# A change to a kernel

A Trainium2 kernel in raw Bass. Each change is traced through the code before it is run; then its result is given, and at the end why.

## The inputs

From the reference program:

~~~python
kernel_name = 'mk_xattn_ffn_d1_seqx_r4_db1f3e'
~~~

The reference program's inputs, by name, type and shape:

~~~text
x: float32 [32, 112, 512]
ctx_2048: float32 [32, 375, 512]
L0_xattn_q_w: float32 [512, 512]
L0_xattn_q_b: float32 [512]
L0_xattn_k_w: float32 [512, 512]
L0_xattn_k_b: float32 [512]
L0_xattn_v_w: float32 [512, 512]
L0_xattn_v_b: float32 [512]
L0_xattn_k_img_w: float32 [512, 512]
L0_xattn_k_img_b: float32 [512]
L0_xattn_v_img_w: float32 [512, 512]
L0_xattn_v_img_b: float32 [512]
L0_xattn_o_w: float32 [512, 512]
L0_xattn_o_b: float32 [512]
L0_xattn_norm_q_w: float32 [512]
L0_xattn_norm_k_w: float32 [512]
L0_xattn_norm_k_img_w: float32 [512]
L0_ffn_w_router: float32 [512]
L0_ffn_wq: float32 [512, 2048]
L0_ffn_bq: float32 [2048]
L0_ffn_wk: float32 [512, 1024]
L0_ffn_bk: float32 [1024]
L0_ffn_wv: float32 [512, 1024]
L0_ffn_bv: float32 [1024]
L0_ffn_wo: float32 [2048, 512]
L0_ffn_w_gate: float32 [512, 2048]
L0_ffn_w_up: float32 [512, 2048]
L0_ffn_w_down: float32 [2048, 512]
L0_ffn_ln1_w: float32 [512]
L0_ffn_ln2_w: float32 [512]
~~~

## The kernel

This version passes the check below. Parts that the changes do not touch are left out, as marked.

~~~python
from contextlib import ExitStack
import concourse.bass as bass
from concourse import mybir
ACT = mybir.ActivationFunctionType
ALU = mybir.AluOpType
AX = mybir.AxisListType
F32 = mybir.dt.float32
F32R = mybir.dt.float32r
BF16 = mybir.dt.bfloat16
B, L, D = 32, 112, 512
IMG, CTX = 257, 375
TXT = CTX - IMG
NH, HD = 16, 32
P = 128
KC = D // P
# ... lines 16 to 30 left out
S = B * TOPK
# ... lines 32 to 49 left out
def build(nc, t, out):
    with ExitStack() as ctx:
# ... lines 52 to 143 left out
        score_now = p1("score_now", [L, 1])
# ... lines 145 to 160 left out
        before = p1("before", [L, B])
# ... lines 162 to 256 left out
        b0_full, b0_done, b1_full, b1_done = sem("b0_full"), sem("b0_done"), sem("b1_full"), sem("b1_done")
# ... lines 258 to 272 left out
        score_ready, out_ready = sem("score_ready"), sem("out_ready")
        xh_stored, out_stored, score_turned = sem("xh_stored"), sem("out_stored"), sem("score_turned")
# ... lines 275 to 277 left out
        rank_step, rank_done, chosen_ready, before_full, hot_ready = sem("rank_step"), sem("rank_done"), sem("chosen_ready"), sem("before_full"), sem("hot_ready")
# ... lines 279 to 281 left out
        hT_full, hT_ready = sem("hT_full"), sem("hT_ready")
# ... lines 283 to 300 left out
        def key_slot(n, k):
            if k == 2:
                return b1_full, b1_done, bank1, 3 * n - 1 if not isinstance(n, int) or n else 0
            return b0_full, b0_done, bank0, 4 * n + k // 2
        def value_slot(n, k):
            if k == 1:
                return b1_full, b1_done, bank1, 3 * n if not isinstance(n, int) or n else 1
            return b0_full, b0_done, bank0, 4 * n + 2 + k // 2
# ... lines 309 to 318 left out
        PIECES = 2 * len(W)
        PIECE_AT = {5 * j // 2: j + 2 for j in range(PIECES - 2)}
# ... lines 321 to 327 left out
        def _(sp):
# ... lines 329 to 354 left out
            def pre():
# ... lines 356 to 370 left out
                for k in range(NT + 2):
# ... lines 372 to 375 left out
                    if k in PIECE_AT:
                        sp.wait_ge(piece_hi, 2 * PIECE_AT[k] - 2)
                        sp.wait_ge(piece_lo, PIECE_AT[k] - 1)
                        load_piece(PIECE_AT[k])
# ... lines 380 to 454 left out
        def _(pool):
# ... lines 456 to 493 left out
            def pre():
# ... lines 495 to 497 left out
                nc.gpsimd.affine_select(out=ident[:], in_=ident[:], compare_op=ALU.not_equal, fill=1.0, base=0,
                                        pattern=[[-1, P]], channel_multiplier=1)
                nc.gpsimd.affine_select(out=later[:], in_=later[:], compare_op=ALU.is_ge, fill=0.0, base=-1,
# ... lines 501 to 515 left out
                for k in range(NT + 1):
# ... lines 517 to 527 left out
                    if k == 25:
# ... lines 529 to 532 left out
                        nc.gpsimd.affine_select(out=causal[:], in_=causal[:], compare_op=ALU.is_ge, fill=MASKED, base=0,
                                                pattern=[[-1, L]], channel_multiplier=1)
                        nc.gpsimd.affine_select(out=ident_bf[:], in_=ident_bf[:], compare_op=ALU.not_equal, fill=1.0, base=0,
# ... lines 536 to 568 left out
                                             bass.IndirectOffsetOnAxis(ap=tok[:, c:c + 1], axis=0)).then_inc(gathered[c], 16)
            def token_roots(cols, turn):
                pool.wait_ge(sums_ready, cols.stop)
                nc.gpsimd.tensor_scalar(sums[:, cols], sums[:, cols], 1.0 / D, RMS_EPS, ALU.mult, ALU.add).then_inc(root_ready, 1)
                pool.wait_ge(root_ready, turn)
                nc.gpsimd.tensor_tensor(rstd[:, cols], sums[:, cols], neg_half[0:L].to_broadcast([L, cols.stop - cols.start]), ALU.pow).then_inc(rstd_ready, 1)
            def value_weights_lo(half, part):
                pool.wait_ge(w_hi_done, half + 1)
                at = (slice(None), slice(2 * part, 2 * part + 2), slice(512 * half, 512 * half + 512))
                return nc.gpsimd.tensor_tensor(wv_lo[at], wv[at], wv_hi[at].bitcast(F32), ALU.subtract)
            def last(i, p):
                pool.wait_ge(tok_ready, 1)
                pool.wait_ge(xh_stored, 16 * EARLY_B)
                pool.wait_ge(scaled, 3 * i + 3)
                pool.wait_ge(k_tail_done, i + 1)
                for c in range(EARLY):
                    gather(c)
                pool.wait_ge(oT_lo_done, i)
                value_weights_lo(0, 0)
                value_weights_lo(0, 1).then_inc(w_lo_done, 1)
                normalise_h(p)
                token_roots(slice(0, EARLY), 1)
                output(p)
                pool.wait_ge(xres_loaded, 16 * i + 16)
                nc.gpsimd.tensor_tensor(x_last[:], x_last[:], out_bias[:], ALU.add).then_inc(xres_ready, 1)
                pool.wait_ge(oT_lo_done, i + KC)
                value_weights_lo(1, 0)
                value_weights_lo(1, 1).then_inc(w_lo_done, 1)
            over_batches(pool, pre, body, last)
            def weights_lo(h):
                pool.wait_ge(w_hi_done, h + 3)
                w, lo, hi = head_weights(h)
                nc.gpsimd.tensor_tensor(lo, w, hi.bitcast(F32), ALU.subtract).then_inc(w_lo_done, 1)
            normalise_h(B - 1)
            output(B - 1)
            weights_lo(0)
            pool.wait_ge(tok_ready, 2)
            pool.wait_ge(xh_stored, 16 * B)
            gather(EARLY)
            weights_lo(1)
            token_roots(slice(EARLY, NC), 2)
            pool.wait_ge(normed_ready, NC)
            weights_lo(2)
            weights_lo(3)
            def rotate(t_):
                pool.wait_ge(head_read, t_ + 1)
                h = HEADS[t_]
                dst = qT[:, h, :] if h < FH else kT[:, h - FH, :]
                nc.gpsimd.tensor_tensor(dst, dst, rotated_half(t_), ALU.add).then_inc(head_ready, 1)
            for t_ in range(NHEAD):
                if t_ + 4 < NHEAD:
                    weights_lo(t_ + 4)
                rotate(t_)
            for h in range(FH):
                pool.wait_ge(w_hi_done, FH + FKV + 2 + h + 1)
                nc.gpsimd.tensor_tensor(wo_lo[:, h, :], wo[:, h, :], wo_hi[:, h % 2].bitcast(F32), ALU.subtract).then_inc(w_lo_done, 1)
            def half_rest(j, e):
                pool.wait_ge(gate_up_hi_done, 2 * j + e + 1)
                w, lo = ((w_gate, w_gate_lo), (w_up, w_up_lo))[e]
                cols = slice(j * P, (j + 1) * P)
                nc.gpsimd.tensor_tensor(lo[:, :, cols], w[:, :, cols], gate_up_hi[:, j % 3, e].bitcast(F32), ALU.subtract).then_inc(gate_up_lo_done, 1)
            def gate_up_rest(j):
                half_rest(j, 0)
# ... lines 632 to 643 stand in the diff
                    gate_up_rest(j + 2)
                pool.wait_ge(down_hi_done, j + 1)
                nc.gpsimd.tensor_tensor(w_down_lo[:, j, :], w_down[:, j, :], down_hi[:, j % 4].bitcast(F32), ALU.subtract).then_inc(down_lo_done, 1)
                if 3 <= j < 3 + KC:
                    pool.wait_ge(row_ready, 2)
                    pool.wait_ge(mid_squared, KC)
                    nc.gpsimd.tensor_tensor(mid_raw[:, j - 3, :], mid_raw[:, j - 3, :], root_row[:], ALU.mult).then_inc(mid_scaled, 1)
            for c in range(NC):
                pool.wait_ge(final_ready, c + 1)
                nc.gpsimd.indirect_dma_start(out.rearrange("b l d -> (b l) d"), bass.IndirectOffsetOnAxis(ap=tok[:, c:c + 1], axis=0),
                                             keep[:, c], None).then_inc(scattered, 16)
            pool.wait_ge(scattered, 16 * NC)
        @block.scalar
        def _(act):
            def split_ctx(n, part):
                cols = CTX_PARTS[part]
                if part == 0:
                    act.wait_ge(ctx_loaded, 16 * n + 16)
                nc.scalar.activation(ctx_hi[:, :, cols], ctx_raw[:, :, cols], ACT.Copy).then_inc(ctx_hi_done, 1)
            def x_hi(t_):
                act.wait_ge(x_loaded[t_ % 4], 32 * (t_ // 4) + 32 if t_ else 16)
                if t_ >= 2:
                    act.wait_ge(qp_full, t_ - 1)
                nc.scalar.activation(xT_hi[t_ % 2][:], xc[t_ % 4], ACT.Copy).then_inc(xT_hi_done, 1)
            def q_squares(t_):
                act.wait_ge(qp_done, t_ + 1)
                if t_:
                    act.wait_ge(q_sq_done, t_)
                nc.scalar.activation(sq_junk[:], q_row[t_ % 2][:], ACT.Square, scale=D ** -0.5, accum_out=tile_sq[:, t_:t_ + 1]).then_inc(q_sq_done, 1)
            def q_scale(t_):
                act.wait_ge(q_inv, t_ + 1)
                nc.scalar.activation(q_row[t_ % 2][:, 0:D], q_row[t_ % 2][:, 0:D], ACT.Copy, scale=tile_inv[:, t_:t_ + 1]).then_inc(q_scaled, 1)
            def q_copy(t_):
                act.wait_ge(q_turn_full, t_ + 1)
                if t_ >= 2:
                    act.wait_ge(q_stored[t_ % 2], 16 * (t_ // 2))
                nc.scalar.activation(q_turned[t_ % 2][:], ps[:, 2 + t_ % 2, :].rearrange("p (c l) -> p c l", c=KC), ACT.Copy).then_inc(q_copied, 1)
            def squares(n, k):
                rows = TOK_ROWS[k]
                _, done, _, slot = key_slot(n, k)
                act.wait_ge(done, slot + 1)
                if isinstance(n, int) and n == 0 and k == 1:
                    act.wait_ge(q_sq_done, NT)
                else:
                    act.wait_ge(sq_done, 3 * n + k - 1)
                nc.scalar.activation(sq_junk[0:rows], proj[0:rows, k - 1, :], ACT.Square, scale=D ** -0.5,
                                     accum_out=sq_sum[0:rows, k:k + 1]).then_inc(sq_done, 1)
            def split_kq(n):
                act.wait_ge(q_loaded, 16 * n + 16)
                nc.scalar.activation(q_hi[:], q_all[:], ACT.Copy)
                for k in range(1, 4):
                    rows = TOK_ROWS[k]
                    cols = slice(KEY_AT[k], KEY_AT[k] + rows)
                    k_turned = ps[:, 2 + k, 0:KC * rows].rearrange("p (c l) -> p c l", c=KC)
                    act.wait_ge(turned, 3 * n + k)
                    nc.scalar.activation(k_hi[:, :, cols], k_turned, ACT.Copy)
                    last = nc.scalar.activation(k_all[:, :, cols], k_turned, ACT.Copy)
                last.then_inc(kq_done, 1)
            def turn_top(i, e):
                act.wait_ge(top_full, 2 * i + e + 1)
                nc.scalar.activation(topT[e][:], ps[:, 7, e * L:(e + 1) * L], ACT.Copy).then_inc(topT_ready, 1)
            def exps(i, g):
                act.wait_ge(st_full, 4 * i + g + 1)
                if g >= 2:
                    act.wait_ge(pv_full, 4 * i + g - 1)
                nc.scalar.activation(prob[0:CHUNK_C, g % 2, 0, :].rearrange("p (j q) -> p j q", j=GH),
                                     ps[0:CHUNK_C, 2:6, 0:L], ACT.Exp).then_inc(exp_done, 1)
                nc.scalar.activation(prob[:, g % 2, 1:3, :].rearrange("p c (j q) -> p j c q", j=GH),
                                     ps[:, 2:6, L:3 * L].rearrange("p j (c q) -> p j c q", c=2), ACT.Exp).then_inc(exp_done, 1)
            def value_image(n, k):
                full, done, bank, slot = value_slot(n, k)
                dst = (v_a, v_b)[k]
                act.wait_ge(full, slot + 1)
                if not isinstance(n, int) or n:
                    act.wait_ge(pv_full, 4 * n)
                nc.scalar.activation(dst[:], bank, ACT.Copy).then_inc(done, 1)
            def value_text(i):
                act.wait_ge(b0_full, 4 * i + 4)
                nc.scalar.activation(v_txt[0:TXT], bank0[0:TXT], ACT.Copy).then_inc(b0_done, 1)
            def o_hi(i):
                act.wait_ge(pv_done, 4 * i + 4)
                nc.scalar.activation(oT_hi[:], oT, ACT.Copy).then_inc(oT_hi_done, 1)
            def pre():
                def query_piece(c):
                    act.wait_ge(centred, c + 1)
                    nc.scalar.activation(w_hi["q"][:, c, :], stage[:, c // 2, D * (c % 2):D * (c % 2) + D], ACT.Copy).then_inc(piece_hi, 1)
                def piece(j):
                    act.wait_ge(piece_loaded[j % 2], 16 * (j // 2) + 16)
                    nc.scalar.activation(w_hi[W[j // 2]][:, 2 * (j % 2):2 * (j % 2) + 2, :],
                                         stage[:, j % 2, :].rearrange("p (c o) -> p c o", c=2), ACT.Copy).then_inc(piece_hi, 2)
                by_segment = pick_rows[:].rearrange("p (g s) -> p g s", s=2)
                x_hi(0)
                for c in range(KC):
                    query_piece(c)
                act.wait_ge(consts_ready, 1)
                for k in range(NT + 1):
                    if k + 1 < NT:
                        x_hi(k + 1)
                    if k:
# ... lines 743 to 752 stand in the diff
                        nc.scalar.activation(pick_c[:, :, TXT:CHUNK_C], by_segment[:, :, 1:2], ACT.Copy)
                    if k == 14:
                        nc.scalar.activation(pick_img[:], by_segment[:, :, 1:2].to_broadcast([P, NG, P]), ACT.Copy).then_inc(pick_ready, 1)
                    if k == 18:
                        act.wait_ge(tails_loaded, 16)
                        nc.scalar.activation(k_tail_hi[:], ctx_tail, ACT.Copy).then_inc(tail_split, 1)
                    if k in (22, 24):
                        split_ctx(0, k // 2 - 11)
                squares(0, 1)
                q_copy(NT - 1)
                squares(0, 2)
                squares(0, 3)
                act.wait_ge(pro_done, 1)
                act.wait_ge(sq_done, 3)
                nc.scalar.activation(sq_junk[0:B, 0:D], tail_proj, ACT.Square, scale=D ** -0.5, accum_out=sq_sum[0:B, 4:5]).then_inc(tail_step, 1)
                act.wait_ge(consts_ready, 3)
                split_kq(0)
                value_image(0, 0)
            def body(i, n, m, p):
                value_image(i, 1)
                if p is not None:
                    o_hi(p)
                else:
                    act.wait_ge(consts_ready, 3)
                value_text(i)
                split_ctx(n, 0)
                split_ctx(n, 1)
                turn_top(i, 0)
                squares(n, 1)
                turn_top(i, 1)
                exps(i, 0)
                squares(n, 2)
                exps(i, 1)
                squares(n, 3)
                exps(i, 2)
                exps(i, 3)
                split_kq(n)
                value_image(n, 0)
            def o_hi_part(i, g):
                act.wait_ge(pv_done, 4 * i + g + 1)
                nc.scalar.activation(oT_hi[:, g], oT[:, g], ACT.Copy).then_inc(oT_hi_done, 1)
            def value_weights_hi(half):
                act.wait_ge(ring_loaded[0], 16)
                cols = slice(512 * half, 512 * half + 512)
                nc.scalar.activation(wv_hi[:, :, cols], wv[:, :, cols], ACT.Copy).then_inc(w_hi_done, 1)
            def token_squares(c):
                act.wait_ge(gathered[c], 16)
                if c:
                    act.wait_ge(sums_ready, c)
                nc.scalar.activation(tok_junk[:], xh_sel[:, c, 1], ACT.Square, accum_out=sums[:, c:c + 1]).then_inc(sums_ready, 1)
            def token_normed(c):
                nc.scalar.activation(normed[:, c], xh_sel[:, c, 1], ACT.Copy, scale=rstd[:, c:c + 1]).then_inc(normed_ready, 1)
            def hT_early(kc):
                act.wait_ge(hT_full, kc + 1)
                at = FH + FKV + kc
                nc.scalar.activation(hT_hi[:, kc, 0:EARLY * L], ps[:, 2 + kc, 0:EARLY * L], ACT.Copy, scale=fvec[:, at:at + 1]).then_inc(hT_hi_done, 1)
            def last(i, p):
                value_image(i, 1)
                o_hi(p)
                value_weights_hi(0)
                value_weights_hi(1)
                token_squares(0)
                turn_top(i, 0)
                turn_top(i, 1)
                token_squares(1)
                exps(i, 0)
                value_text(i)
                token_squares(2)
                exps(i, 1)
                exps(i, 2)
                o_hi_part(i, 0)
                act.wait_ge(rstd_ready, 1)
                token_normed(0)
                exps(i, 3)
                o_hi_part(i, 1)
# ... lines 828 to 838 stand in the diff
                if t_ == 0:
                    act.wait_ge(b1_full, o_slot(B - 1) + 1)
                if t_ >= 4:
                    act.wait_ge(head_full, t_ - 3)
                w, _, hi = head_weights(t_)
                nc.scalar.activation(hi, w, ACT.Copy).then_inc(w_hi_done, 1)
            for h in range(4):
                weights_hi(h)
            act.wait_ge(rope_full, 2)
            for k, table in enumerate((cos, sin)):
                nc.scalar.activation(table[:], ps[:, 6 + k, 0:S], ACT.Copy).then_inc(rope_ready, 1)
            for k, table in enumerate((cos_k, sin_k)):
                nc.scalar.activation(table[:], ps[:, 6 + k, 0:S], ACT.Copy, scale=FSCALE).then_inc(rope_ready, 1)
            for kc in range(KC):
                at = FH + FKV + kc
                act.wait_ge(hT_full, KC + 2 * (kc // 2) + 2)
                nc.scalar.activation(hT_hi[:, kc, EARLY * L:S], ps[:, kc // 2, L * (kc % 2):L * (kc % 2 + 1)], ACT.Copy,
                                     scale=fvec[:, at:at + 1]).then_inc(hT_hi_done, 1)
            for h in range(4, FH + FKV):
                weights_hi(h)
            act.wait_ge(val_ready, 2 * NC)
            act.wait_ge(ring_loaded[2], 16)
            def turn_evac(k):
                c = k % NC
                act.wait_ge(pT_full, k + 1)
                h = k // NC
                if c == 0 and h >= 2:
                    act.wait_ge(attn_full, h - 1)
                nc.scalar.activation(probT[h % 2][:, 0:c + 1, c * L:(c + 1) * L],
                                     ps[0:L, 6, 0:(c + 1) * L].rearrange("t (b q) -> t b q", b=c + 1), ACT.Copy).then_inc(pT_ready, 1)
            def attn_rounded(h):
                act.wait_ge(attn_full, h + 1)
                nc.scalar.activation(attn_hi[:, h, :], ps[:, 7, 0:S], ACT.Copy).then_inc(attn_hi_done, 1)
            def gate_up_rounded(j):
                if j >= 3:
                    act.wait_ge(mlp_full, j - 2)
                for e, w in enumerate((w_gate, w_up)):
                    nc.scalar.activation(gate_up_hi[:, j % 3, e], w[:, :, j * P:(j + 1) * P], ACT.Copy).then_inc(gate_up_hi_done, 1)
            def wo_rounded(h):
                if h == FH // 2:
                    act.wait_ge(ring_loaded[2], 32)
                if h >= 2:
                    act.wait_ge(o_step, h - 1)
                nc.scalar.activation(wo_hi[:, h % 2], wo[:, h, :], ACT.Copy).then_inc(w_hi_done, 1)
            def hidden_rounded(j):
                act.wait_ge(hid_ready, j + 1)
                if j >= 3:
                    act.wait_ge(down_step, j - 2)
                nc.scalar.activation(m_hi[:, j % 3, :], m_prod[:, j % 2, :], ACT.Copy).then_inc(m_hi_done, 1)
            for k in range(FH * NC + LAG + 2):
                if k % NC == 0 and k >= 2 * NC:
                    attn_rounded(k // NC - 2)
                if LAG <= k < FH * NC + LAG:
                    turn_evac(k - LAG)
                if k < FH * NC:
                    c = k % NC
                    n_keys = (c + 1) * L
                    act.wait_ge(top_ready, k + 1)
                    if k < AMONG:
                        act.wait_ge(head_ready, NHEAD - 2 * AMONG + k + 1)
                    if k > LAG:
                        act.wait_ge(pT_full, k - LAG)
                    nc.scalar.activation(prob2[:, k % (LAG + 1), 0:n_keys], ps[0:L, 4 + k % 2, 0:n_keys], ACT.Exp, bias=neg_top[:, c:c + 1],
# ... lines 902 to 941 left out
        def _(dve):
# ... lines 943 to 984 left out
            def normalise(i, g):
                dve.wait_ge(pv_full, 4 * i + g + 1)
                bank = ps[:, 6 + g % 2, 0:4 * L].rearrange("p (k q) -> p k q", k=4)
                nc.vector.reciprocal(rec[:], bank[:, 2:4]).then_inc(norm_step, 1)
                dve.wait_ge(norm_step, 8 * i + 2 * g + 1)
                nc.vector.tensor_tensor(o_two[:], bank[:, 0:2], rec[:], ALU.mult).then_inc(norm_step, 1)
                dve.wait_ge(norm_step, 8 * i + 2 * g + 2)
                if g == 0 and (not isinstance(i, int) or i):
                    dve.wait_ge(oT_lo_done, i)
                nc.vector.scalar_tensor_tensor(oT[:, g], o_two[:, 0], v_bias[:, g:g + 1], o_two[:, 1], ALU.add, ALU.add).then_inc(pv_done, 1)
# ... lines 995 to 1007 left out
            def ranks(q):
                dve.wait_ge(score_turned, q + 1)
                score_row = ps[0:L, 7, 2 * L:3 * L]
                nc.vector.scalar_tensor_tensor(equal, score_row, score_now[:], later[:], ALU.is_equal, ALU.mult).then_inc(rank_step, 1)
                dve.wait_ge(rank_step, q + 1)
                nc.vector.scalar_tensor_tensor(equal, score_row, score_now[:], equal, ALU.is_ge, ALU.subtract,
                                               accum_out=rank[:, bass.ds(q, 1)]).then_inc(rank_done, 1)
# ... lines 1015 to 1019 left out
            def pre():
                def piece(j):
                    dve.wait_ge(piece_hi, 2 * j + 2)
                    c2 = slice(2 * (j % 2), 2 * (j % 2) + 2)
                    nc.vector.tensor_tensor(w_lo[W[j // 2]][:, c2, :], stage[:, j % 2, :].rearrange("p (c o) -> p c o", c=2),
                                            w_hi[W[j // 2]][:, c2, :].bitcast(F32), ALU.subtract).then_inc(piece_lo, 1)
# ... lines 1026 to 1032 left out
                piece(0)
                piece(1)
# ... lines 1035 to 1041 left out
                for k in range(1, NT):
# ... lines 1043 to 1046 left out
                    if k - 4 in PIECE_AT:
                        piece(PIECE_AT[k - 4])
# ... lines 1049 to 1083 left out
            def choose(rows, turn):
                dve.wait_ge(rank_done, rows.stop)
# ... lines 1086 to 1093 left out
                                        slot_far[:].unsqueeze(1).to_broadcast(many), ALU.is_equal).then_inc(hot_ready, 1)
            def tokens(chunks, turn):
                dve.wait_ge(tok_full, turn)
                nc.vector.tensor_tensor(tok[:, chunks], ps[0:L, RANK_BANK[turn], B + chunks.start:B + chunks.stop], token_base[:, chunks], ALU.add).then_inc(tok_ready, 1)
            def body(i, n, m, p):
                group_max(i, 0)
                if m is None:
                    dve.wait_ge(topk_loaded, 16 * 3)
                    choose(slice(0, EARLY_B), 1)
                if p is not None:
                    o_rest(p)
                group_max(i, 1)
                if p is not None:
                    add_residual(p)
                group_max(i, 2)
                if p is None:
                    dve.wait_ge(pro_full, 2)
                    nc.vector.tensor_copy(v_tail, ps[0:B, 6, :]).then_inc(pro_done, 1)
                if p is not None:
                    ln2(p)
                if m is None:
                    place(slice(0, EARLY_B), 1)
                group_max(i, 3)
                add_bias(n, 1)
                if p is not None:
                    score(p)
                add_bias(n, 2)
                if m is None:
                    tokens(slice(0, EARLY), 1)
                scale_k(n, 1)
                add_tail(i, 0)
                add_bias(n, 3)
                scale_k(n, 2)
                if p is not None:
                    ranks(p)
                normalise(i, 0)
                add_tail(i, 1)
                scale_k(n, 3)
                normalise(i, 1)
                add_tail(i, 2)
                add_tail(i, 3)
                normalise(i, 2)
                tail_keys(n)
                normalise(i, 3)
            def o_rest_part(i, g):
                dve.wait_ge(oT_hi_done, i + g + 1)
                nc.vector.tensor_tensor(oT_lo[:, g], oT[:, g], oT_hi[:, g].bitcast(F32), ALU.subtract).then_inc(oT_lo_done, 1)
            def hT_rest(kc):
                at = FH + FKV + kc
                dve.wait_ge(hT_hi_done, kc + 1)
                nc.vector.scalar_tensor_tensor(hT_lo[:, kc, 0:EARLY * L], ps[:, 2 + kc, 0:EARLY * L], fvec[:, at:at + 1],
                                               hT_hi[:, kc, 0:EARLY * L].bitcast(F32), ALU.mult, ALU.subtract).then_inc(hT_ready, 1)
            def last(i, p):
                group_max(i, 0)
                o_rest(p)
                group_max(i, 1)
                group_max(i, 2)
                add_residual(p)
                group_max(i, 3)
                ln2(p)
                score(p)
                normalise(i, 0)
                normalise(i, 1)
# ... lines 1157 to 1167 stand in the diff
            dve.wait_ge(b1_full, o_slot(B - 1) + 1)
            dve.wait_ge(xres_ready, B)
            dve.wait_ge(xh_stored, 16 * (B - 1))
            dve.wait_ge(out_ready, B - 1)
            nc.vector.tensor_tensor(xh[:, 0], bank1[0:L], x_last[:], ALU.add).then_inc(b1_done, 1)
# ... lines 1173 to 1178 stand in the diff
                dve.wait_ge(val_full, m + 1)
                nc.vector.tensor_tensor(vals[:, c, cols], ps[0:L, 2 + m % 4, :], bv_row[:, cols], ALU.add).then_inc(val_ready, 1)
            dve.wait_ge(fvec_loaded, 32)
            score(B - 1)
            add_value_bias(0)
            ranks(B - 1)
            choose(slice(EARLY_B, B), 2)
            place(slice(EARLY_B, B), 2)
            tokens(slice(EARLY, NC), 2)
            add_value_bias(1)
            add_value_bias(2)
# ... lines 1190 to 1198 stand in the diff
                dve.wait_ge(hT_hi_done, KC + 2 * (kc // 2) + 2)
                nc.vector.scalar_tensor_tensor(hT_lo[:, kc, EARLY * L:S], ps[:, kc // 2, L * (kc % 2):L * (kc % 2 + 1)], fvec[:, at:at + 1],
                                               hT_hi[:, kc, EARLY * L:S].bitcast(F32), ALU.mult, ALU.subtract).then_inc(hT_ready, 1)
            for m in range(5, 2 * NC):
                add_value_bias(m)
            dve.wait_ge(rope_ready, 4)
            dve.wait_ge(out_stored, 16 * B + 16)
            def rope(t_, parts=range(3)):
                if 0 in parts:
                    dve.wait_ge(head_full, t_ + 1)
                    if t_ >= 4:
                        dve.wait_ge(head_ready, t_ - 3 if t_ < NHEAD - AMONG else t_ - 1)
                h = HEADS[t_]
                head, bias = ps[:, t_ % 2, 0:S], fvec[:, h:h + 1]
                dst = qT[:, h, :] if h < FH else kT[:, h - FH, :]
                c_, s_ = (cos, sin) if h < FH else (cos_k, sin_k)
                r = rotated_half(t_)
                if 0 in parts:
                    nc.vector.scalar_tensor_tensor(r[0:HALF], head[HALF:P], bias[HALF:P], s_[HALF:P], ALU.add, ALU.mult)
                if 1 in parts:
                    nc.vector.scalar_tensor_tensor(r[HALF:P], head[0:HALF], bias[0:HALF], s_[0:HALF], ALU.add, ALU.mult)
                if 2 in parts:
                    nc.vector.scalar_tensor_tensor(dst, head, bias, c_[:], ALU.add, ALU.mult).then_inc(head_read, 1)
            for t_ in range(NHEAD - AMONG):
                rope(t_)
            def scale_probs(k):
                c = k % NC
                dve.wait_ge(prob_ready, k + 1)
                nc.vector.reciprocal(prob_sum[:, c:c + 1], prob_sum[:, c:c + 1]).then_inc(inv_ready, 1)
                dve.wait_ge(inv_ready, k + 1)
                part = prob2[:, k % (LAG + 1), 0:(c + 1) * L]
                nc.vector.tensor_scalar(part, part, prob_sum[:, c:c + 1], None, ALU.mult).then_inc(prob_scaled, 1)
            for k in range(FH * NC + LAG + 3):
                c = k % NC
                if k < FH * NC:
                    dve.wait_ge(att_full, k + 1)
                    nc.vector.tensor_reduce(neg_top[:, c:c + 1], ps[0:L, 4 + k % 2, 0:(c + 1) * L], AX.X, ALU.max, negate=True).then_inc(top_ready, 1)
                if 1 <= k <= FH * NC:
                    scale_probs(k - 1)
                if k < 2:
                    rope(NHEAD - AMONG + k)
                elif k < 8:
                    rope(NHEAD - 2 + (k - 2) // 3, range((k - 2) % 3, (k - 2) % 3 + 1))
                if 2 * NC <= k < 6 * NC and c == 2:
                    e = k // NC - 2
                    if e:
                        dve.wait_ge(gate_step, e)
                    else:
                        dve.wait_ge(head_read, FH + FKV)
                    nc.vector.scalar_tensor_tensor(gate_junk[:], xh_sel[:, e, 1], 1.0, wr[:], ALU.mult, ALU.mult,
                                                   accum_out=sel_score[:, e:e + 1]).then_inc(gate_step, 1)
                if k == 26:
                    dve.wait_ge(gate_exp, 1)
                    nc.vector.tensor_scalar(gate_e[:], gate_e[:], 1.0, None, ALU.add).then_inc(gate_step, 1)
                if k == 27:
                    dve.wait_ge(gate_step, NC + 1)
                    nc.vector.reciprocal(gate[:], gate_e[:]).then_inc(gate_step, 1)
                if k == 28:
                    dve.wait_ge(gate_step, NC + 2)
                    nc.vector.tensor_scalar(gate_e[:], gate[:], -1.0, 1.0, ALU.mult, ALU.add).then_inc(gate_step, 1)
                if 7 * NC <= k < 11 * NC and c == 3:
                    e = k // NC - 7
                    if e == 0:
# ... lines 1262 to 1320 left out
        def _(pe):
# ... lines 1322 to 1432 left out
            def weighted_values(i, g, n):
                pe.wait_ge(exp_done, 8 * i + 2 * g + 2)
                if g == 0:
                    pe.wait_ge(vtail_loaded, 16 * i + 16)
                    pe.wait_ge(b0_done, 4 * i + 4)
# ... lines 1438 to 1496 left out
            def body(i, n, m, p):
# ... lines 1498 to 1511 left out
                scores(i, 3)
                keys(n, 1)
                if m is None:
                    find_tokens(range(EARLY), 1)
                turn_top(i, 1)
                scores_T(i, 0)
                keys(n, 2)
                if p is not None:
                    pe.wait_ge(topT_ready, 2 * i + 2)
                    turn_score(p)
                scores_T(i, 1)
                if m is None:
                    pe.wait_ge(tok_ready, 1)
                weighted_values(i, 0, n)
                values(n, 0, range(0, 2))
                scores_T(i, 2)
                if p is not None:
                    pe.wait_ge(rank_done, i)
                weighted_values(i, 1, n)
                scores_T(i, 3)
                values(n, 0, range(2, 4))
                weighted_values(i, 2, n)
                weighted_values(i, 3, n)
                for k in range(1, 4):
                    turn(n, k)
                values(n, 1)
            def output_part(i, g):
                if g == 0:
                    pe.wait_ge(b1_done, o_slot(i))
                pe.wait_ge(oT_lo_done, i + g + 1)
                made = project(bank1[0:L], oT_hi, oT_lo, slice(0, L), "o", range(g, g + 1))
                if g == KC - 1:
                    made.then_inc(b1_full, 1)
            def fill(bank, turns):
                for _ in range(turns):
                    nc.tensor.transpose(ps[:, bank, 0:P], ident[:], ident[:])
            def last(i, p):
                scores(i, 0)
                values(i, 2, range(0, 2))
                scores(i, 1)
                output(p, range(0, 2))
                scores(i, 2)
                pe.wait_ge(pv_done, 4 * i)
                turn_top(i, 0)
                output(p, range(2, 4))
                scores(i, 3)
                values(i, 2, range(2, 4))
                turn_top(i, 1)
                scores_T(i, 0)
                pe.wait_ge(b1_done, o_slot(p) + 1)
                fill(1, 10)
                scores_T(i, 1)
                weighted_values(i, 0, None)
                scores_T(i, 2)
                weighted_values(i, 1, None)
                scores_T(i, 3)
                weighted_values(i, 2, None)
                weighted_values(i, 3, None)
                output_part(i, 0)
                output_part(i, 1)
                pe.wait_ge(normed_ready, EARLY)
                for kc in range(KC):
                    for c in range(EARLY):
# ... lines 1575 to 1582 stand in the diff
            over_batches(pe, pre, body, last)
            def value_tile(m, chunks=range(KC)):
                half, c = VALUE_TILES[m]
                if 0 in chunks:
                    pe.wait_ge(w_lo_done, half + 1)
                    if m >= 4:
                        pe.wait_ge(val_ready, m - 3)
                cols, w_cols = slice(c * L, (c + 1) * L), slice(512 * half, 512 * half + 512)
                for kc in chunks:
                    if m in (0, 2 * EARLY):
                        pe.wait_ge(hT_ready, KC * (m > 0) + kc + 1)
                    made = mm3(ps[0:L, 2 + m % 4, :], hT_hi[:, kc, cols], hT_lo[:, kc, cols], wv_hi[:, kc, w_cols], wv_lo[:, kc, w_cols],
                               kc == 0, kc == KC - 1)
                if KC - 1 in chunks:
# ... lines 1597 to 1622 stand in the diff
            def project_head(t_):
                pe.wait_ge(w_lo_done, t_ + 3)
                if t_ >= 2:
                    pe.wait_ge(head_read, t_ - 1)
                _, lo, hi = head_weights(t_)
                for kc in range(KC):
                    made = mm3(ps[:, t_ % 2, 0:S], hi[:, kc, :], lo[:, kc, :], hT_hi[:, kc, :], hT_lo[:, kc, :], kc == 0, kc == KC - 1)
                made.then_inc(head_full, 1)
            for t_ in range(NHEAD - AMONG):
                project_head(t_)
            pe.wait_ge(val_ready, 2 * NC)
            def att(k):
                h, c = k // NC, k % NC
                if c == 0:
                    pe.wait_ge(head_ready, FKV + h + 1)
                if k >= 2:
                    pe.wait_ge(prob_ready, k - 1)
                o_ = ps[0:L, 4 + k % 2, 0:(c + 1) * L]
                nc.tensor.matmul(o_, qT[:, h, c * L:(c + 1) * L], kT[:, h // 2, 0:(c + 1) * L], start=True, stop=False)
                nc.tensor.matmul(o_[:, c * L:(c + 1) * L], ident_bf[:], causal[:], start=False, stop=True).then_inc(att_full, 1)
            def turn_probs(k):
                c = k % NC
                pe.wait_ge(prob_scaled, k + 1)
                if k:
                    pe.wait_ge(pT_ready, k)
                for b in range(c + 1):
                    last = nc.tensor.transpose(ps[0:L, 6, b * L:(b + 1) * L], prob2[:, k % (LAG + 1), b * L:(b + 1) * L], ident[0:L, 0:L])
                last.then_inc(pT_full, 1)
            def weigh(h):
                pe.wait_ge(pT_ready, NC * h + NC)
                if h:
                    pe.wait_ge(attn_ready, h)
                for b in range(NC):
                    last = nc.tensor.matmul(ps[:, 7, b * L:S], vals[:, b, (h // 2) * FD:(h // 2 + 1) * FD], probT[h % 2][:, b, b * L:S],
                                            start=b == 0, stop=b == NC - 1)
                last.then_inc(attn_full, 1)
            def output_T(h, chunks=range(KC)):
                if 0 in chunks:
                    pe.wait_ge(attn_ready, h + 1)
                    pe.wait_ge(w_lo_done, FH + FKV + 2 + h + 1)
                    if h == 0:
                        pe.wait_ge(head_read, NHEAD)
                for kc in chunks:
                    cols = slice(kc * P, (kc + 1) * P)
                    last = mm3(ps[:, kc, 0:S], wo_hi[:, h % 2, cols], wo_lo[:, h, cols], attn_hi[:, h, :], attn_lo[:, h % 2], h == 0, h == FH - 1)
                    if h == 0:
                        for c in range(NC):
                            last = nc.tensor.matmul(ps[:, kc, c * L:(c + 1) * L], xh_sel[:, c, 1, cols], ident[0:L, 0:L], start=False, stop=False)
                    if h == FH - 1:
                        last.then_inc(mid_full, 1)
                if h < FH - 1 and KC - 1 in chunks:
                    last.then_inc(o_step, 1)
            pe.wait_ge(consts2, 2)
            for k in range(FH * NC):
                if k % NC == 0 and k >= 2 * NC:
                    weigh(k // NC - 2)
                att(k)
                if k < AMONG:
                    project_head(NHEAD - AMONG + k)
                if k >= LAG:
                    turn_probs(k - LAG)
                if k % NC == 2 and 2 * NC <= k < FH * NC - NC:
                    output_T(k // NC - 2)
                elif k == FH * NC - 2:
                    output_T(FH - 3, first)
# ... lines 1688 to 1693 left out
            output_T(FH - 2, first)
            weigh(FH - 1)
            output_T(FH - 2, second)
# ... lines 1697 to 1800 left out
~~~

## The check

Each version is built for the chip and then run in the instruction-level simulator with its race detector on. The run must end, and the outputs must be finite and agree with the reference within bounds. A version can fail by a data race, a semaphore race, a deadlock, NaN or inf, wrong values, a read of memory that it has not written, or a refusal by the build. The simulator fills memory that was never written with NaN and refuses most reads of bytes that still belong to an earlier tile.

## Change 1, to the kernel above

~~~diff
--- before.py
+++ after.py
@@ -632,12 +632,11 @@
                 half_rest(j, 1)
             gate_up_rest(0)
             gate_up_rest(1)
-            half_rest(2, 0)
             pool.wait_ge(sums_ready, NC + 1)
             nc.gpsimd.tensor_tensor(rstd[:], sums[:], neg_half[0:L].to_broadcast([L, NC]), ALU.pow).then_inc(rstd_ready, 1)
             pool.wait_ge(rstd_ready, 3)
             nc.gpsimd.tensor_tensor(sums[:], sums[:], pos_half[0:L].to_broadcast([L, NC]), ALU.pow).then_inc(root_ready, 1)
-            half_rest(2, 1)
+            gate_up_rest(2)
             pool.wait_ge(silu_step, 1)
             for j in range(FC):
                 if 0 < j < FC - 2:
@@ -743,10 +742,10 @@
                         q_squares(k - 1)
                     if k >= 2:
                         q_copy(k - 2)
+                    if k - 3 in PIECE_AT:
+                        piece(PIECE_AT[k - 3])
                     if k:
                         q_scale(k - 1)
-                    if k - 3 in PIECE_AT:
-                        piece(PIECE_AT[k - 3])
                     if k == 12:
                         act.wait_ge(pick_loaded, 16)
                         nc.scalar.activation(pick_c[:, :, 0:TXT], by_segment[:, :, 0:1].to_broadcast([P, NG, TXT]), ACT.Copy)
@@ -828,11 +827,11 @@
                 token_normed(1)
                 token_normed(2)
                 act.wait_ge(fvec_loaded, 16)
+                o_hi_part(i, 2)
                 hT_early(0)
-                o_hi_part(i, 2)
+                o_hi_part(i, 3)
                 for kc in range(1, KC):
                     hT_early(kc)
-                o_hi_part(i, 3)
             over_batches(act, pre, body, last)
             def weights_hi(t_):
                 act.wait_ge(*((ring_loaded[1], 16) if t_ < FKV else (ring_loaded[0], 32)))
@@ -1157,11 +1156,11 @@
                 o_rest_part(i, 0)
                 o_rest_part(i, 1)
                 normalise(i, 2)
+                normalise(i, 3)
                 o_rest_part(i, 2)
-                normalise(i, 3)
                 o_rest_part(i, 3)
-                ranks(p)
                 dve.wait_ge(fvec_loaded, 16)
+                dve.wait_ge(hT_full, KC)
                 hT_rest(0)
                 hT_rest(1)
             over_batches(dve, pre, body, last)
@@ -1173,6 +1172,7 @@
             ln2(B - 1)
             hT_rest(2)
             hT_rest(3)
+            ranks(B - 2)
             def add_value_bias(m):
                 half, c = VALUE_TILES[m]
                 cols = slice(512 * half, 512 * half + 512)
@@ -1190,9 +1190,9 @@
             dve.wait_ge(gathered[EARLY], 16)
             nc.vector.scalar_tensor_tensor(normed_last[:], xh_sel[:, EARLY, 1], 1.0, xh_sel[:, EARLY, 1], ALU.mult, ALU.mult,
                                            accum_out=sums[:, EARLY:NC]).then_inc(sums_ready, 1)
-            add_value_bias(3)
             dve.wait_ge(rstd_ready, 2)
             nc.vector.tensor_scalar(normed_last[:], xh_sel[:, EARLY, 1], rstd[:, EARLY:NC], None, ALU.mult).then_inc(normed_ready, 1)
+            add_value_bias(3)
             add_value_bias(4)
             for kc in range(KC):
                 at = FH + FKV + kc
@@ -1575,8 +1575,6 @@
                         made = nc.tensor.transpose(ps[:, 2 + kc, c * L:(c + 1) * L], normed[:, c, kc * P:(kc + 1) * P], ident[0:L, 0:L])
                     made.then_inc(hT_full, 1)
                 output_part(i, 2)
-                pe.wait_ge(b0_done, 4 * i + 4)
-                fill(0, 6)
                 pe.wait_ge(pv_done, 4 * i + 4)
                 turn_score(p)
                 output_part(i, 3)
@@ -1597,26 +1595,26 @@
                     made.then_inc(val_full, 1)
             first, second = range(0, 2), range(2, 4)
             value_tile(0)
-            value_tile(1, first)
+            value_tile(1)
+            value_tile(2, range(0, 1))
             turn_score(B - 1)
-            value_tile(1, second)
+            value_tile(2, range(1, 3))
             count_before(slice(EARLY_B, B), 2)
-            value_tile(2, range(0, 1))
+            value_tile(2, range(3, KC))
+            value_tile(3, range(0, 1))
             find_tokens(range(EARLY, NC), 2)
-            value_tile(2, range(1, KC))
+            value_tile(3, range(1, KC))
             pe.wait_ge(rope_loaded, 32)
             pe.wait_ge(rank_done, B)
             for k, table in enumerate((cos_tab, sin_tab)):
                 nc.tensor.matmul(ps[:, 6 + k, 0:S], table[:], hot, start=True, stop=True).then_inc(rope_full, 1)
-            value_tile(3)
-            value_tile(4, first)
+            value_tile(4)
+            value_tile(5, first)
             pe.wait_ge(normed_ready, NC)
             for kc in range(KC):
                 made = nc.tensor.transpose(ps[:, kc // 2, L * (kc % 2):L * (kc % 2 + 1)], normed_last[:, kc * P:(kc + 1) * P], ident[0:L, 0:L])
                 if kc % 2:
                     made.then_inc(hT_full, 2)
-            value_tile(4, second)
-            value_tile(5, first)
             value_tile(5, second)
             value_tile(6)
             value_tile(7)
~~~

### Trace

1. Hunks in order.
- Pool tail: `half_rest(2, 0)` moves below the two pows and joins `half_rest(2, 1)` as `gate_up_rest(2)`; `gate_up_lo_done`, `sums_ready`, `rstd_ready`.
- ACT pre: `piece(PIECE_AT[k - 3])` now precedes `q_scale(k - 1)`; `piece_hi`, `stage`, `w_hi`.
- ACT last: `o_hi_part(i, 2)` and `(i, 3)` move earlier among the `hT_early` calls; `oT_hi`, `oT_hi_done`.
- DVE last: `normalise(i, 3)` before `o_rest_part(i, 2)`; `ranks(p)` leaves; a wait `hT_full >= KC` is added.
- DVE tail: `ranks(B - 2)` appears after `hT_rest(3)`; `add_value_bias(3)` goes behind the `normed_last` scaling.
- PE last: the `b0_done` wait and `fill(0, 6)` go.
- PE tail: value tiles 1 to 5 are interleaved differently with `turn_score`, `count_before`, `find_tokens`, the rope matmuls and the late transposes; banks 2 to 5.

2. Pool. Old order: gate half of j=2, wait `sums_ready` NC+1 = 5, two pows, up half. New: both halves after the pows. Could the producer of the fifth `sums_ready` need `gate_up_lo_done` 5? That producer is in lines left out. What is printed: the up half of j=2 already stood behind this wait, so no producer could need all of column 2. `rstd` and `sums` raised to ±0.5 feed the token normalisation, and `mid_raw` is multiplied by `root_row` afterwards. Slot 2 of `gate_up_hi` is reused only at j=5, behind ACT's `mlp_full` 3. Counts remain 5 and 6. No cycle is visible.

3. ACT pre. `PIECE_AT` is {0:2, 2:3, 5:4, 7:5, 10:6, ...}. First trip k=3: `piece(2)` needs the load SP issues at its k=0, after `piece_hi >= 2` and `piece_lo >= 1`. ACT's four `query_piece` calls give 4, and DVE's `piece(0)` gives 1. Middle trip k=10: `piece(5)` needs SP's k=7, with `piece_hi >= 8` (ACT's `piece(3)` at k=5) and `piece_lo >= 4` (DVE's `piece(3)` at its k=6). Could any of that need `q_scale(9)`, now behind it? DVE trip 6 and SP trip 7 are at least two tiles earlier by these indices; SP's x-load and store lines are left out, but its trip bound NT+2 against ACT's NT+1 suggests it trails. The last trips keep the same three-trip distance. `piece` and `q_scale` share no buffer.

4. ACT last against DVE last, i = 31. `o_hi(p)` ran 31 times, so `oT_hi_done` is 31 and parts bring 32 to 35. ACT: part 2 waits `pv_done` 4i+3, part 3 waits 4i+4. DVE: normalise 2, normalise 3, then `o_rest_part(2)` waiting 34 and `(3)` waiting 35. Both normalises precede the waits on ACT, so the order is acyclic. Normalise 3 needs `pv_full` 4i+4 from `weighted_values(i, 3)`, issued by PE before `output_part(i, 0)`. It writes `oT[:, 3]`, while `o_rest_part(2)` reads `oT[:, 2]`: disjoint. Shared `rec` and `o_two` are paced by `norm_step`.

5. The new wait `hT_full >= KC`. PE raises it to 4 after `output_part(i, 0)`, `(i, 1)` and `normed_ready >= EARLY`. Those need `o_rest_part` 0 and 1, which stand earlier on DVE, and ACT's `token_normed` calls, which stand before `o_hi_part(i, 2)`. PE does not need DVE's later work to reach 4, and the late increments of 2 sit behind `normed_ready` NC, so the threshold cannot be met out of turn.

6. `ranks(B - 2)` late. It reads bank 7 columns 2L:3L, `score_now` and `later`. Who could overwrite the row between `turn_score(p)` and the new place? PE afterwards runs `output_part(i, 3)` in bank 1, `value_tile(0)` in bank 2, tile 1 in bank 3, tile 2 chunk 0 in bank 4, then `turn_score(B - 1)`. The last touches bank 7 and turns a score that `score(B - 1)` makes; that call stands after `ranks(B - 2)` on DVE, whose queue the Trainium skill's PSUM page calls strict FIFO. The wait inside `turn_score` is in lines left out. The rope matmuls write bank 7 only after `rank_done >= B`.
 `score_now` is likewise rewritten only by `score(B - 1)`, later on the same queue. `ln2(B - 1)` now precedes these ranks, but neither rank operand is one it must produce. What `equal` overlays is left out.
 `rank_step` and `rank_done` reach 31 here and 32 at `ranks(B - 1)`, still in order.

7. Does the delay make a cycle? Before `ranks(B - 2)` DVE waits `b1_full`, needing `output_part(i, 3)`, which follows `turn_score(p)`; that needs only `score(p)`, long done. The `hT_rest` calls need ACT's `hT_early`. No printed wait of 31 on `rank_done` lies ahead of these; `choose` and the rope wait want B.

8. PE last, removed wait. Does bank 0 lose a guard? `weighted_values(i, 0, None)` already executes `pe.wait_ge(b0_done, 4 * i + 4)` at g == 0, earlier on PE, so the removed wait was met. The fill results have no reader among the printed lines; later bank-0 groups restart. The `pv_done` 4i+4 wait before `turn_score(p)` remains, so normalise 3's read of bank 7 is over.

9. PE value tiles. Tile 2 is split 0, 1–2, 3; tile 3 is 0, 1–3; tile 5 is 0–1, 2–3: each chunk once, `start` at kc 0, `val_full` at kc 3, in order m. Do the interleaved writers share a bank? `turn_score` uses 7 beside tile 2's bank 4. `RANK_BANK` is left out. Before the change, tile 3 wrote bank 5 with no printed `tok_ready` wait after `find_tokens`, and `tokens` reads that rank bank; tile 1 (bank 3) was finished but still unread there, and tile 2 (bank 4) was open around it. That points away from 3 to 5, so tile 3's early start in bank 5 appears separate. Bank 5's former reader is `hT_rest(3)`, covered by tile 0's wait for `hT_ready` 4.
 Tile 4 (bank 2) waits `val_ready` 1, tile 5 (bank 3) waits 2, tile 7 waits 4.

10. DVE bias order. DVE does biases 0, ranks, choose, place, tokens, 1, 2, squares, `rstd_ready` 2, `normed_last`, then 3 and 4. PE reaches `find_tokens` without needing `val_ready`. Tiles 4 and 5 need 1 and 2, both ahead of the gather wait. PE's `normed_ready` NC needs the scaling, which now waits on no later tile. Bias 4 needs tile 4, issued before the transposes; the late `hT_rest` loop needs transposes, issued before tile 5's second half; bias 5 follows. Tile 7's `val_ready` 4 is bias 3. Acyclic.
 The two writes of `normed_last` are now adjacent, but `rstd_ready` 2 comes from Pool after `sums_ready` NC, which the first write increments: ordered.

11. Weighing. No fault was found. The riskiest access is `ranks(B - 2)` reading bank 7 late; it is closed by `score(B - 1)` coming after it on DVE, ahead of `turn_score(B - 1)`. Residual doubt lies in the hidden `turn_score`, `equal` and the SP loop. The forecast is that the version passes.

Verdict before the run: it passes the check (chance of passing: 84 in 100).

### Result

The version failed with a data race.

~~~text
RaceCondition: Single-core race (core 0)
WRITE(score_now) without proper synchronization with prior op READ(score_now) which is DVE instruction #1390, but this WRITE is only synchronized with DVE instructions through #1389.
Prior Instruction I-3316 : DVE TensorScalarPtr wait:S[rank_step]>=31 out=[dt.float32@equal_set:[[112, 112], [1, 112]], dt.float32@rank_set+30:[[32, 112], [1, 1]]] in=[dt.float32@ps_set+3808:[[4096, 112], [1, 112]], dt.float32@score_now_set:[[1, 112], [1, 1]], dt.float32@equal_set:[[112, 112], [1, 112]]] op0=AluOpType.is_ge reverse0=False op1=AluOpType.subtract reverse1=False apply_transpose=False is_tensor_scalar_addr=False is_scalar_tensor_tensor=True is_tensor_tensor_scan=False negate_second_output=False  update:S[rank_done]++1
Current Instruction I-3320 : DVE TensorScalarPtr wait:S[out_stored]>=512 out=[dt.float32@out_sb_set:[[512, 112], [1, 512]], dt.float32@score_now_set:[[1, 112], [1, 1]]] in=[dt.float32@xh_set+512:[[1024, 112], [1, 512]], 1, dt.float32@wr_set:[[512, 112], [1, 512]]] op0=AluOpType.mult reverse0=False op1=AluOpType.mult reverse1=False apply_transpose=False is_tensor_scalar_addr=False is_scalar_tensor_tensor=True is_tensor_tensor_scan=False negate_second_output=False  update:S[score_ready]++1
~~~

## Trying a fix

The message names two DVE instructions. The prior one, #1390, is the `is_ge` of `ranks(B - 2)`: it waits `rank_step` 31, reads `score_now` and raises `rank_done`. The current one is `score(B - 1)`, which rewrites `score_now` after waiting `out_stored` 512 and is synchronized only through #1389, the `is_equal` that `rank_step` counts. The moved `ranks(B - 2)` set this off: before `score(B - 1)` only `fvec_loaded` 32 is printed, and queue order does not order a read against a later write on DVE. A repair must put completion of that read before the write. `dve.wait_ge(rank_done, B - 1)` directly before `score(B - 1)` does this and keeps the late ranks. It also carries the order through `score_ready` to PE, whose `turn_score(B - 1)` rewrites the row, and to `equal` in `ranks(B - 1)`.

~~~diff
--- before.py
+++ after.py
@@ -1180,4 +1180,5 @@
                 nc.vector.tensor_tensor(vals[:, c, cols], ps[0:L, 2 + m % 4, :], bv_row[:, cols], ALU.add).then_inc(val_ready, 1)
             dve.wait_ge(fvec_loaded, 32)
+            dve.wait_ge(rank_done, B - 1)
             score(B - 1)
             add_value_bias(0)
~~~

The 31 calls of `ranks` up to B - 2 raise `rank_done` to exactly 31, all earlier on DVE, so the new wait orders #1390 before the write and waits on no later work. `ranks(B - 2)` needs only the turned score of B - 2, which PE issues before its last output part, so no cycle is seen. What remains is a second fault hidden by the first, likely in the reordered value tiles or the unprinted rank bank. Passing is the likelier outcome. Chance of passing: 88 in 100.

The patched version passed the check.

The pass confirms that ordering `score(B - 1)` behind `rank_done` 31 removes the race, and the check found no fault behind it; the patched version was not run on a chip. The wait cures the fault and keeps the late `ranks(B - 2)`. That the order reaches `turn_score(B - 1)` "through `score_ready` to PE" is a guess: that function is left out.

## Why change 1 failed

The deciding rule is the message's: program order between two Vector instructions is not synchronization. A wait on a reader's first instruction proves nothing about its second.

In the passing kernel `ranks(p)` stood in `last`, before the `hT_rest` calls, the residual add and `ln2(B - 1)`. Waits on later Vector results there likely covered it; `ln2` is not printed.

For the chip the case is unclear. The Trainium skill's VectorE page measures a stale same-engine read-after-write, which is not this case of a scalar read followed by a later accumulator write.

The trace in hindsight. Step 6 went wrong. It found the exact pair, saying that `score_now` "is likewise rewritten only by `score(B - 1)`, later on the same queue", and so leaned on the "strict FIFO" that it had just used for the bank 7 row. That is queue order; it was taken for synchronization between the two Vector instructions. Step 11 names the bank 7 row as the riskiest access instead of `score_now`.

The printed code hinted otherwise. `ranks` waits on `rank_step` between its own two Vector instructions, so this kernel does not rely on queue order there. The VectorE page says that its DRAIN is no data-visibility fence. A look at the new neighbours, from `ranks(B - 2)` to `score(B - 1)`, shows no printed wait on `rank_done` before the rewrite. Step 7 did note that no wait for 31 on `rank_done` stood ahead, but used it only against a deadlock. The counts in steps 2 to 5 and 10 hold.

To carry over. When a block moves next to another on the same engine and the second rewrites what the first reads, look for a wait on the reader's own completion semaphore, or on a later result whose completion implies the reader's, or for an explicit drain between the two. A wait on an earlier step of the reader, or on a DMA that did not itself wait for the reader, does not cover its last instruction.
